# A change to a kernel

A Trainium2 kernel in raw Bass. Each change is traced through the code before it is run; then its result is given, and at the end why.

## The inputs

From the reference program:

~~~python
kernel_name = 'mk_adj_resnorm_d2_adj_r2_e32a69'
~~~

The reference program's inputs, by name, type and shape:

~~~text
x: float32 [4096, 256]
adj: bool [4096, 4096]
L0_gnn_masked_x: float32 [4096, 256]
L0_gnn_Wlq: float32 [256, 256]
L0_gnn_Wlk: float32 [256, 256]
L0_gnn_Wlv: float32 [256, 256]
L0_gnn_blv: float32 [256]
L0_gnn_Wgq: float32 [256, 256]
L0_gnn_Wgk: float32 [256, 256]
L0_gnn_Wgv: float32 [256, 256]
L0_gnn_bgv: float32 [256]
L0_gnn_Wes: float32 [256, 1]
L0_gnn_Wev: float32 [256, 256]
L0_gnn_bev: float32 [256]
L1_gnn_Wq: float32 [256, 256]
L1_gnn_Wk: float32 [256, 256]
L1_gnn_Wv: float32 [256, 256]
~~~

## The kernel

This version passes the check below. Parts that the changes do not touch are left out, as marked.

~~~python
from contextlib import ExitStack
import concourse.bass as bass
from concourse import mybir
F32 = mybir.dt.float32
F32R = mybir.dt.float32r
BF16 = mybir.dt.bfloat16
U8 = mybir.dt.uint8
U16 = mybir.dt.uint16
ALU = mybir.AluOpType
ACT = mybir.ActivationFunctionType
AX = mybir.AxisListType
P = 128
N = 4096
D = 256
H = D // P
TILES = N // P
PAIRS = TILES // 2
CHUNK = 1024
CHUNKS = N // CHUNK
BANK = 512
GROUP = 4
GROUPS = TILES // GROUP
RING = 3
SLAB = 4
SCALE = float(D) ** -0.5
EPS = 1e-5
MASKED = (-1e9, -1e30)
# ... lines 28 to 45 stand in the diff
    with eng.Fori(1 - layer, count) as i:
        body(i)
def wait_used(eng, sem, value):
    if not isinstance(value, int) or value > 0:
        eng.wait_ge(sem, value)
def steps(eng, layer, step):
    first = Tile(layer, 0, 0)
    step(None, first, first.after(1))
    def body(pair):
        for par in range(2):
            cur = Tile(layer, pair, par)
# ... lines 57 to 64 stand in the diff
            return ctx.enter_context(nc.semaphore(name))
        size = {F32: 4, F32R: 4, BF16: 2, U8: 1, U16: 2}
        top = [-(-nc.sbuf_base // 32) * 32]
        def place(name, shape, dt, at=None):
            nbytes = size[dt]
            for d in shape[1:]:
                nbytes *= d
            where = top if at is None else at
            t = nc.alloc_sbuf_tensor_at(name, shape, dt, offset=where[0])
            where[0] += -(-nbytes // 32) * 32
            return t
        keys_hi = place("keys_hi", [P, H, N], F32R)
        keys_lo = place("keys_lo", [P, H, N], F32R)
        values_at = list(top)
        values = place("values", [P, TILES, 2 * D], F32R)
        probs_at = list(top)
        probs = place("probs", [P, 2, N], F32)
        ring_at = list(top)
        pt_hi = place("pt_hi", [P, RING, BANK], F32R)
# ... lines 84 to 91 stand in the diff
        edge_v = place("edge_v", [P, 2, D], F32)
# ... lines 93 to 95 left out
        w_ev = place("w_ev", [P, 2, H, D], F32R)
        w_q = place("w_q", [P, 2, H, D], F32R)
        ident = place("ident", [P, P], F32)
        u_bc = place("u_bc", [P, D], F32)
        wes_bc = place("wes_bc", [P, D], F32)
        gv_bc = place("gv_bc", [P, D], F32)
        bev_bc = place("bev_bc", [P, D], F32)
# ... lines 103 to 112 left out
        rstd = place("rstd", [P, 1], F32)
# ... lines 114 to 129 stand in the diff
        x_bar = place("x_bar", [P, H, P], F32, ring_at)
        gk = place("gk", [P, H, P], F32, ring_at)
        x_total = place("x_total", [P, H], F32, ring_at)
        ones_f = place("ones_f", [P, P], F32, ring_at)
        raw = {w: place(f"raw_{w}", [P, H, D], F32, values_at)
# ... lines 135 to 139 left out
        ps_scores = [psum(f"ps_scores{i}", CHUNK) for i in range(2)]
# ... lines 141 to 157 stand in the diff
        stored = [sem(f"stored{i}") for i in range(2)]
        const_set = sem("const_set")
        ident_set = sem("ident_set")
# ... lines 161 to 178 stand in the diff
        rt_mm = sem("rt_mm")
        rt_hi = sem("rt_hi")
        rt_lo = sem("rt_lo")
        q_mm = sem("q_mm")
        q_hi = sem("q_hi")
        q_lo = sem("q_lo")
        edge_mm = sem("edge_mm")
        edge_set = sem("edge_set")
        global_dot = sem("global_dot")
        edge_dot = sem("edge_dot")
        scores_mm = sem("scores_mm")
        mask_set = sem("mask_set")
# ... lines 191 to 193 left out
        pt_mm = sem("pt_mm")
# ... lines 195 to 199 left out
        epi_step = sem("epi_step")
# ... lines 201 to 207 stand in the diff
        @block.sync
# ... lines 209 to 243 stand in the diff
                    sp.dma_start(rows_max[:, t.par], masked_x[bass.ds(t.n * P, P), :]).then_inc(s, 16)
                    sp.dma_start(rows_res[:, t.par], x[bass.ds(t.n * P, P), :]).then_inc(s, 16)
                else:
                    sp.dma_start(rows_max[:, t.par], x1_pairs[bass.ds(t.pair * P, P), t.par * D:(t.par + 1) * D]
                                 ).then_inc(s, 16)
            def load_adj(t):
                sp.dma_start(adj8[:, t.par * N:(t.par + 1) * N], a["adj"][bass.ds(t.n * P, P), :]
                             ).then_inc(adj_in[t.par], 16)
            def load_adj_t(t, c):
# ... lines 253 to 294 stand in the diff
            pool.wait_ge(const_set, 1)
            nc.gpsimd.affine_select(out=ident[:], in_=ident[:], compare_op=ALU.not_equal, fill=1.0, base=0,
                                    pattern=[[-1, P]], channel_multiplier=1).then_inc(ident_set, 1)
            nc.gpsimd.memset(ones_f[:], 1.0).then_inc(ones_set, 1)
            nc.gpsimd.memset(f32(ones[:]), 1.0).then_inc(ones_set, 1)
# ... lines 300 to 302 left out
            def norm(t):
# ... lines 304 to 311 left out
                pool.wait_ge(normed, t.n + 1)
                if t.layer == 0:
                    to = x1[bass.ds(t.n * P, P), :]
                else:
                    to = out_pairs[bass.ds(t.pair * P, P), t.par * D:(t.par + 1) * D]
                nc.gpsimd.dma_start(to, out_rows[:, t.par]).then_inc(stored[t.par], 16)
            def step(cur, nxt, far):
# ... lines 319 to 331 stand in the diff
        @block.tensor
        def _(pe):
            def split_mm(dst, lhs, rhs, start=True, stop=True):
                terms = [(h, i, j) for h in range(H) for i, j in ((0, 0), (0, 1), (1, 0))]
                for n, (h, i, j) in enumerate(terms):
                    last = nc.tensor.matmul(dst, lhs(i, h), rhs(j, h), start=start and n == 0,
                                            stop=stop and n == len(terms) - 1)
                return last
            def transpose_w(dst, w):
                for h in range(H):
                    for k in range(H):
                        last = nc.tensor.transpose(dst[:, h * D + k * P:h * D + k * P + P],
# ... lines 344 to 352 stand in the diff
                for k in range(H):
                    last = nc.tensor.matmul(ps_scores[0][:, h * D:(h + 1) * D], raw["Wq"][:, k, h * P:(h + 1) * P],
                                            raw["Wk"][:, k, :], start=k == 0, stop=k == H - 1)
            last.then_inc(setup_mm, 1)
            pe.wait_ge(setup_lo, 2)
            for h in range(H):
                for k in range(H):
                    last = nc.tensor.matmul(ps_scores[1][:, h * D:(h + 1) * D], wlq_t[:, k, h * P:(h + 1) * P],
                                            wlk_t[:, k, :], start=k == 0, stop=k == H - 1)
# ... lines 362 to 417 stand in the diff
                last.then_inc(scores_mm, 1)
            def prob_transposes(t, g):
                if g % 2 == 0:
                    pe.wait_ge(exped, t.n * CHUNKS + (g // 2 + 1))
                for b in range(GROUP):
                    col = (g * GROUP + b) * P
                    last = nc.tensor.transpose(ps_t[g % 2][:, b * P:(b + 1) * P], probs[:, t.par, col:col + P],
                                               ident[:])
                last.then_inc(pt_mm, 1)
            def values_product(t, g):
                for b in range(GROUP):
# ... lines 429 to 431 left out
                    last = nc.tensor.matmul(ps_out[:, 0:D], pt_lo[:, g % RING, sl], values[:, j, 0:D],
                                            start=False, stop=j == TILES - 1, skip_group_check=True)
# ... lines 434 to 457 stand in the diff
                        pe.wait_ge(pt_lo_set, cur.n * GROUPS + (g + 1))
                        if g + 2 < GROUPS:
                            prob_transposes(cur, g + 2)
# ... lines 461 to 473 stand in the diff
                            last = nc.tensor.matmul(ps_proj[:, h * P:(h + 1) * P], wgk[:, k, h * P:(h + 1) * P],
                                                    x_bar[:, k], start=k == 0, stop=k == H - 1)
                    last.then_inc(global_mm, 1)
                    for k in range(H):
                        last = nc.tensor.matmul(ps_out[:, 0:D], x_bar[:, k], wgv[:, k], start=k == 0, stop=k == H - 1)
                    last.then_inc(global_mm, 1)
                    pe.wait_ge(global_set, 1)
                    for k in range(H):
# ... lines 482 to 498 stand in the diff
            act.wait_ge(setup_mm, 3)
            hi(wgq_t[:], ps_out[:]).then_inc(setup_hi, 1)
            act.wait_ge(setup_mm, 4)
            hi(w_v1[:, 0], ps_proj[:]).then_inc(setup_hi, 1)
            act.wait_ge(setup_mm, 5)
# ... lines 504 to 524 stand in the diff
                        act.wait_ge(adj_in[t.par], t.layer_loads())
# ... lines 526 to 529 left out
                nc.scalar.activation(mask[:, c], src, ACT.Copy, scale=-MASKED[t.layer], bias=MASKED[t.layer]
                                     ).then_inc(mask_set, 1)
            def next_mask(t, c):
                act.wait_ge(masked, t.n * CHUNKS + (c + 1 - CHUNKS))
                mask_chunk(t, c)
            def exp_chunk(t, c):
# ... lines 536 to 541 left out
                chunk = probs[:, t.par, c * CHUNK:(c + 1) * CHUNK]
# ... lines 543 to 553 stand in the diff
                    wait_used(act, out_read, t.n)
                else:
# ... lines 556 to 582 stand in the diff
                    exp_chunk(nxt, 1)
# ... lines 584 to 599 stand in the diff
            def lo(dst, src, hi_half):
                return nc.vector.tensor_tensor(dst, src, f32(hi_half), ALU.subtract)
            dve.wait_ge(setup_mm, 1)
            nc.vector.tensor_copy(wlq_t[:], ps_t[0][:]).then_inc(setup_lo, 1)
            dve.wait_ge(setup_mm, 2)
            nc.vector.tensor_copy(wlk_t[:], ps_t[1][:]).then_inc(setup_lo, 1)
            dve.wait_ge(setup_hi, 3)
            lo(w_v[:, 1], raw["Wlv"][:], w_v[:, 0]).then_inc(setup_lo, 1)
            lo(w_ev[:, 1], raw["Wev"][:], w_ev[:, 0]).then_inc(setup_lo, 1)
            lo(blv_lo[:], blv[:], blv_hi[:]).then_inc(setup_lo, 1)
            dve.wait_ge(setup_hi, 5)
            lo(w_v1[:, 1], ps_proj[:], w_v1[:, 0]).then_inc(setup_lo, 1)
            dve.wait_ge(setup_hi, 6)
            lo(w_q1[:, 1], ps_scores[0][:, 0:BANK], w_q1[:, 0]).then_inc(setup_lo, 1)
# ... lines 614 to 641 stand in the diff
                                            ).then_inc(mean_step, 1)
                dve.wait_ge(global_mm, 1)
                nc.vector.tensor_copy(gk[:], ps_proj[:, 0:D]).then_inc(global_set, 1)
                dve.wait_ge(biases_in, 16 * 5)
                dve.wait_ge(global_mm, 2)
                nc.vector.tensor_tensor(gv_bc[:], ps_out[:, 0:D], gv_bc[:], ALU.add).then_inc(global_set, 1)
                dve.wait_ge(global_mm, 3)
# ... lines 649 to 655 stand in the diff
                                                   scalar=0.0, op0=ALU.mult, op1=ALU.add,
# ... lines 657 to 673 stand in the diff
                                               in1=mask[:, c], scale=1.0, scalar=-3e38, op0=ALU.add, op1=ALU.max,
                                               accum_out=row_max[:, t.par, c:c + 1]).then_inc(masked, 1)
            def set_max(t):
                dve.wait_ge(masked, t.n * CHUNKS + CHUNKS)
                wait_used(dve, exped, t.n * CHUNKS - CHUNKS)
                nc.vector.tensor_reduce(neg_max[:, t.par:t.par + 1], row_max[:, t.par, 0:6 if t.layer == 0 else 5],
                                        AX.X, ALU.max, negate=True).then_inc(max_set, 1)
# ... lines 681 to 683 left out
            def epilogue(t):
# ... lines 685 to 726 left out
                dve.drain()
# ... lines 728 to 742 stand in the diff
                if nxt is not None:
                    mask_scores(nxt, 3)
# ... lines 745 to 761 stand in the diff
                    dve.wait_ge(w1_out, 32)
                else:
# ... lines 764 to 771 stand in the diff
        'L1_gnn_Wk', 'L1_gnn_Wv']
# ... lines 773 to 788 left out
~~~

## The check

Each version is built for the chip and then run in the instruction-level simulator with its race detector on. The run must end, and the outputs must be finite and agree with the reference within bounds. A version can fail by a data race, a semaphore race, a deadlock, NaN or inf, wrong values, a read of memory that it has not written, or a refusal by the build. The simulator fills memory that was never written with NaN and refuses most reads of bytes that still belong to an earlier tile.

## Change 1, to the kernel above

~~~diff
--- before.py
+++ after.py
@@ -28,18 +28,28 @@
 FLOOR = -1e29
 TINY = 1e-30
 EPI_STEPS = (7, 3)
-BODY = 2 * SLAB
+UNIT = 2
+UNITS = TILES // UNIT
+BODY = 2 * SLAB // UNIT
 class Tile:
     def __init__(self, layer, pair, par):
         self.layer, self.pair, self.par = layer, pair, par
         self.n = pair * 2 + (TILES * layer + par)
+        self.m = pair + PAIRS * layer
     def after(self, k):
         q = self.par + k
         return Tile(self.layer, self.pair + q // 2, q % 2)
     def loads(self, dmas=1):
-        return (self.pair + (PAIRS * self.layer + 1)) * (16 * dmas)
+        return (self.m + 1) * (16 * dmas)
     def layer_loads(self, dmas=1):
         return (self.pair + 1) * (16 * dmas)
+class Unit:
+    def __init__(self, layer, i, b):
+        self.layer, self.i, self.b, self.slot = layer, i, b, b % 2
+        self.u = i * BODY + b
+        self.n = i * BODY + (UNITS * layer + b)
+    def after(self):
+        return Unit(self.layer, self.i + (self.b + 1) // BODY, (self.b + 1) % BODY)
 def loop(eng, layer, count, body):
     if layer == 0:
         body(0)
@@ -57,8 +67,18 @@
             step(cur, cur.after(1), cur.after(2))
     loop(eng, layer, PAIRS - 1, body)
     cur = Tile(layer, PAIRS - 1, 0)
-    step(cur, cur.after(1), None)
+    step(cur, cur.after(1), Tile(1, 0, 0) if layer == 0 else None)
     step(cur.after(1), None, None)
+def units(eng, layer, step):
+    step(Unit(layer, 0, 0), None)
+    def body(i):
+        for b in range(BODY):
+            u = Unit(layer, i, b)
+            step(u.after(), u)
+    loop(eng, layer, UNITS // BODY - 1, body)
+    for b in range(BODY):
+        u = Unit(layer, UNITS // BODY - 1, b)
+        step(u.after() if b < BODY - 1 else None, u)
 def adj_resnorm(nc, a, out):
     with ExitStack() as ctx:
         def sem(name):
@@ -84,8 +104,8 @@
         pt_lo = place("pt_lo", [P, RING, BANK], F32R)
         adj8 = place("adj8", [P, 2 * N], U8)
         mask = place("mask", [P, CHUNKS, CHUNK], BF16)
-        q_split = place("q_split", [P, 2, 2, H, P], F32R)
-        r_split = place("r_split", [P, 2, 2, H, P], F32R)
+        q_split = place("q_split", [P, 2, H, 2 * P], F32R)
+        r_split = place("r_split", [P, 2, H, 2 * P], F32R)
         rows_q = place("rows_q", [P, 2, D], F32)
         rows_max = place("rows_max", [P, 2, D], F32)
         rows_res = place("rows_res", [P, 2, D], F32)
@@ -114,16 +134,15 @@
         minus_half = place("minus_half", [P, 1], F32)
         eps = place("eps", [P, 1], F32)
         w_v = place("w_v", [P, 2, H, D], F32R, probs_at)
+        slab = place("slab", [P, 2, SLAB, D], F32, probs_at)
+        x_hi = place("x_hi", [P, 2, H, UNIT * P], F32R, probs_at)
+        x_lo = place("x_lo", [P, 2, H, UNIT * P], F32R, probs_at)
         w_v1 = place("w_v1", [P, 2, H, D], F32R, probs_at)
         w_q1 = place("w_q1", [P, 2, H, D], F32R, probs_at)
-        slab = place("slab", [P, 2, SLAB, D], F32, probs_at)
-        x_hi = place("x_hi", [P, 2, H, P], F32R, probs_at)
-        x_lo = place("x_lo", [P, 2, H, P], F32R, probs_at)
         blv = place("blv", [1, D], F32, probs_at)
         blv_hi = place("blv_hi", [1, D], F32R, probs_at)
         blv_lo = place("blv_lo", [1, D], F32R, probs_at)
         ones = place("ones", [1, P], F32R, probs_at)
-        x_sums = place("x_sums", [P, TILES, H], F32, probs_at)
         wgk = place("wgk", [P, H, D], F32, ring_at)
         wgv = place("wgv", [P, H, D], F32, ring_at)
         wgq_t = place("wgq_t", [P, H, D], F32, ring_at)
@@ -141,17 +160,18 @@
         ps_t = [psum(f"ps_t{i}", BANK) for i in range(2)]
         ps_out = psum("ps_out", BANK)
         ps_proj = psum("ps_proj", BANK)
-        ps_value = [ps_scores[0][:, 0:D], ps_scores[1][:, 0:D]]
+        ps_value = [ps_scores[s][:, 0:BANK] for s in range(2)]
+        ps_sum = [ps_out[:, 0:1], ps_scores[0][:, BANK:BANK + 1]]
         x1 = nc.dram_tensor("x1_rows", (N, D), F32).ap()
         w1_kept = nc.dram_tensor("w1_kept", (2, P, 2 * H * D), F32).ap()
         x1_pairs = x1.rearrange("(n two) d -> n (two d)", two=2)
         out_pairs = out.rearrange("(n two) d -> n (two d)", two=2)
         adj16 = a["adj"].bitcast(U16)
         masked_x, x = a["L0_gnn_masked_x"], a["x"]
-        weights_in = sem("weights_in")
+        weights_in = [sem(f"weights_in{i}") for i in range(2)]
         biases_in = sem("biases_in")
         slab_in = [sem(f"slab_in{i}") for i in range(2)]
-        rows_q_in = [sem(f"rows_q_in{i}") for i in range(2)]
+        rows_q_in = sem("rows_q_in")
         rows_res_in = [[sem(f"rows_res_in{l}{i}") for i in range(2)] for l in range(2)]
         adj_in = [sem(f"adj_in{i}") for i in range(2)]
         adj_t_in = [sem(f"adj_t_in{c}") for c in range(CHUNKS)]
@@ -161,18 +181,20 @@
         ones_set = sem("ones_set")
         floor_set = sem("floor_set")
         w1_out = sem("w1_out")
-        w1_in = sem("w1_in")
+        w_v1_in = sem("w_v1_in")
+        w_q1_in = sem("w_q1_in")
         setup_mm = sem("setup_mm")
         setup_hi = sem("setup_hi")
         setup_lo = sem("setup_lo")
         xt_mm = sem("xt_mm")
         xt_hi = sem("xt_hi")
         xt_lo = sem("xt_lo")
-        xt_kept = sem("xt_kept")
+        keys_hi_set = sem("keys_hi_set")
+        keys_lo_set = sem("keys_lo_set")
         value_mm = sem("value_mm")
         value_hi = sem("value_hi")
         value_lo = sem("value_lo")
-        x_summed = sem("x_summed")
+        sums_read = sem("sums_read")
         mean_step = sem("mean_step")
         global_mm = sem("global_mm")
         global_set = sem("global_set")
@@ -201,7 +223,6 @@
         stats_set = sem("stats_set")
         var_step = sem("var_step")
         normed = sem("normed")
-        values_flat = values[:].rearrange("p t d -> p (t d)")
         def f32(t):
             return t.bitcast(F32)
         block = ctx.enter_context(nc.Block())
@@ -209,35 +230,28 @@
         def _(sp):
             def w_rows(w):
                 return w.rearrange("(h p) d -> p h d", p=P)
-            for w in ("Wlq", "Wlk", "Wgq", "Wlv", "Wev"):
-                sp.dma_start(raw[w][:], w_rows(a["L0_gnn_" + w])).then_inc(weights_in, 16)
-            for w in ("Wq", "Wk", "Wv"):
-                sp.dma_start(raw[w][:], w_rows(a["L1_gnn_" + w])).then_inc(weights_in, 16)
-            sp.dma_start(blv[:], a["L0_gnn_blv"].rearrange("(o d) -> o d", o=1)).then_inc(weights_in, 16)
+            for w in ("Wlq", "Wlk"):
+                sp.dma_start(raw[w][:], w_rows(a["L0_gnn_" + w])).then_inc(weights_in[0], 16)
+            for w in ("Wgq", "Wlv", "Wev"):
+                sp.dma_start(raw[w][:], w_rows(a["L0_gnn_" + w])).then_inc(weights_in[1], 16)
+            for w in ("Wv", "Wq", "Wk"):
+                sp.dma_start(raw[w][:], w_rows(a["L1_gnn_" + w])).then_inc(weights_in[1], 16)
+            sp.dma_start(blv[:], a["L0_gnn_blv"].rearrange("(o d) -> o d", o=1)).then_inc(weights_in[1], 16)
             def load_slabs(layer, rows, end, start=0):
                 view = rows.rearrange("(g s p) d -> g p s d", s=SLAB, p=P)
                 for g in range(start, end):
                     if g >= 2:
-                        sp.wait_ge(xt_mm, TILES * layer + SLAB * (g - 1))
+                        sp.wait_ge(xt_mm, UNITS * layer + SLAB // UNIT * (g - 1))
+                    if layer == 1:
+                        for par in range(2):
+                            sp.wait_ge(stored[par], 16 * (SLAB // 2) * (g + 1))
                     sp.dma_start(slab[:, g % 2], view[g]).then_inc(slab_in[g % 2], 16)
-            flat = "p k h d -> p (k h d)"
-            load_slabs(0, x, 2)
-            sp.wait_ge(setup_lo, 7)
-            sp.dma_start(w1_kept[0], f32(w_v1[:]).rearrange(flat)).then_inc(w1_out, 16)
-            sp.dma_start(w1_kept[1], f32(w_q1[:]).rearrange(flat)).then_inc(w1_out, 16)
-            load_slabs(0, x, TILES // SLAB, 2)
-            sp.dma_start(wgk[:], w_rows(a["L0_gnn_Wgk"])).then_inc(biases_in, 16)
-            sp.dma_start(wgv[:], w_rows(a["L0_gnn_Wgv"])).then_inc(biases_in, 16)
-            for t, name in ((gv_bc, "bgv"), (bev_bc, "bev")):
-                row = a["L0_gnn_" + name].rearrange("(o d) -> o d", o=1)
-                sp.dma_start(t[:], row.to_broadcast([P, D])).then_inc(biases_in, 16)
-            sp.dma_start(wes_bc[:], a["L0_gnn_Wes"].rearrange("d o -> o d").to_broadcast([P, D])).then_inc(biases_in, 16)
             def load_rows_q(t):
                 if t.layer == 0:
-                    sp.dma_start(rows_q[:, t.par], masked_x[bass.ds(t.n * P, P), :]).then_inc(rows_q_in[t.par], 16)
+                    rows = masked_x[bass.ds(t.pair * (2 * P), 2 * P), :].rearrange("(t p) d -> p t d", p=P)
                 else:
-                    sp.dma_start(rows_q[:, t.par], x1_pairs[bass.ds(t.pair * P, P), t.par * D:(t.par + 1) * D]
-                                 ).then_inc(rows_q_in[t.par], 16)
+                    rows = x1_pairs[bass.ds(t.pair * P, P), :].rearrange("p (t d) -> p t d", d=D)
+                sp.dma_start(rows_q[:], rows).then_inc(rows_q_in, 16)
             def load_rows_res(t):
                 s = rows_res_in[t.layer][t.par]
                 if t.layer == 0:
@@ -253,42 +267,55 @@
                 sp.dma_start_transpose(adj8.bitcast(U16)[:, c * CHUNK:(c + 1) * CHUNK],
                                        adj16[c * CHUNK:(c + 1) * CHUNK, bass.ds(t.pair * P, P)]
                                        ).then_inc(adj_t_in[c], 16)
-            for layer in range(2):
-                first = Tile(layer, 0, 0)
-                if layer == 1:
-                    sp.wait_ge(mask_set, CHUNKS * TILES)
-                    for c in range(CHUNKS):
-                        load_adj_t(first, c)
-                    for par in range(2):
-                        sp.wait_ge(stored[par], 16 * PAIRS)
+            def step(cur, nxt, far):
+                if far is not None:
+                    if far.layer == 0:
+                        if cur is not None:
+                            sp.wait_ge(mask_set, far.n * CHUNKS - CHUNKS)
+                        load_adj(far)
+                    elif far.par == 0:
+                        sp.wait_ge(mask_set, far.n * CHUNKS)
+                        for c in range(CHUNKS):
+                            load_adj_t(far, c)
+                    if far.par == 0:
+                        sp.wait_ge(rt_mm, far.m)
+                        if cur.layer == 0:
+                            sp.wait_ge(global_dot, far.n)
+                            sp.wait_ge(edge_dot, far.n)
+                        if far.layer != cur.layer:
+                            for par in range(2):
+                                sp.wait_ge(stored[par], 16)
+                        load_rows_q(far)
+                if nxt is not None and cur is not None:
+                    wait_used(sp, normed, nxt.n - 1)
+                    load_rows_res(nxt)
+                if far is not None and cur is not None and far.layer != cur.layer:
                     sp.wait_ge(w1_out, 32)
-                    sp.dma_start(f32(w_v[:]).rearrange(flat), w1_kept[0]).then_inc(w1_in, 16)
-                    sp.dma_start(f32(w_q[:]).rearrange(flat), w1_kept[1]).then_inc(w1_in, 16)
-                    load_slabs(1, x1, TILES // SLAB)
-                load_rows_q(first)
-                load_rows_res(first)
-                if layer == 0:
-                    load_adj(first)
-                def step(cur, nxt, far):
-                    if far is not None:
-                        if layer == 0:
-                            if cur is not None:
-                                sp.wait_ge(mask_set, far.n * CHUNKS - CHUNKS)
-                            load_adj(far)
-                        elif far.par == 0:
-                            sp.wait_ge(mask_set, far.n * CHUNKS)
-                            for c in range(CHUNKS):
-                                load_adj_t(far, c)
-                        if cur is not None or layer == 1:
-                            sp.wait_ge(rt_mm, far.n - 1)
-                        if cur is not None and layer == 0:
-                            sp.wait_ge(global_dot, far.n - 1)
-                            sp.wait_ge(edge_dot, far.n - 1)
-                        load_rows_q(far)
-                    if nxt is not None and cur is not None:
-                        wait_used(sp, normed, nxt.n - 1)
-                        load_rows_res(nxt)
-                steps(sp, layer, step)
+                    sp.wait_ge(q_mm, PAIRS)
+                    sp.dma_start(f32(w_q[:]).rearrange(flat), w1_kept[1]).then_inc(w_q1_in, 16)
+            flat = "p k h d -> p (k h d)"
+            first = Tile(0, 0, 0)
+            load_rows_q(first)
+            load_slabs(0, x, 2)
+            sp.wait_ge(setup_lo, 7)
+            sp.dma_start(w1_kept[0], f32(w_v1[:]).rearrange(flat)).then_inc(w1_out, 16)
+            sp.dma_start(w1_kept[1], f32(w_q1[:]).rearrange(flat)).then_inc(w1_out, 16)
+            load_slabs(0, x, TILES // SLAB, 2)
+            sp.dma_start(wgk[:], w_rows(a["L0_gnn_Wgk"])).then_inc(biases_in, 16)
+            sp.dma_start(wgv[:], w_rows(a["L0_gnn_Wgv"])).then_inc(biases_in, 16)
+            for t, name in ((gv_bc, "bgv"), (bev_bc, "bev")):
+                row = a["L0_gnn_" + name].rearrange("(o d) -> o d", o=1)
+                sp.dma_start(t[:], row.to_broadcast([P, D])).then_inc(biases_in, 16)
+            sp.dma_start(wes_bc[:], a["L0_gnn_Wes"].rearrange("d o -> o d").to_broadcast([P, D])).then_inc(biases_in, 16)
+            load_rows_res(first)
+            load_adj(first)
+            steps(sp, 0, step)
+            first = Tile(1, 0, 0)
+            sp.wait_ge(pt_mm, (TILES - 1) * GROUPS)
+            sp.dma_start(f32(w_v[:]).rearrange(flat), w1_kept[0]).then_inc(w_v1_in, 16)
+            load_slabs(1, x1, TILES // SLAB)
+            load_rows_res(first)
+            steps(sp, 1, step)
         @block.gpsimd
         def _(pool):
             nc.gpsimd.memset(ident[:], 0.0).then_inc(const_set, 1)
@@ -319,13 +346,12 @@
                 if cur is not None:
                     norm(cur)
             for layer in range(2):
-                def body(i):
-                    for b in range(BODY):
-                        j, s = i * BODY + b, b % 2
-                        pool.wait_ge(xt_lo, j + (TILES * layer + 1))
-                        nc.gpsimd.tensor_copy(keys_hi[:, :, bass.ds(j * P, P)], f32(x_hi[:, s])).then_inc(xt_kept, 1)
-                        nc.gpsimd.tensor_copy(keys_lo[:, :, bass.ds(j * P, P)], f32(x_lo[:, s])).then_inc(xt_kept, 1)
-                loop(pool, layer, TILES // BODY, body)
+                def keep_lo(t, v):
+                    if t is not None:
+                        pool.wait_ge(xt_lo, t.n + 1)
+                        nc.gpsimd.tensor_copy(keys_lo[:, :, bass.ds(t.u * (UNIT * P), UNIT * P)], f32(x_lo[:, t.slot])
+                                              ).then_inc(keys_lo_set, 1)
+                units(pool, layer, keep_lo)
                 steps(pool, layer, step)
             for par in range(2):
                 pool.wait_ge(stored[par], 2 * 16 * PAIRS)
@@ -344,9 +370,10 @@
                                                    w[:, k, h * P:(h + 1) * P], ident[:])
                 return last
             pe.wait_ge(ident_set, 1)
-            pe.wait_ge(weights_in, 16 * 9)
+            pe.wait_ge(weights_in[0], 16 * 2)
             transpose_w(ps_t[0], raw["Wlq"]).then_inc(setup_mm, 1)
             transpose_w(ps_t[1], raw["Wlk"]).then_inc(setup_mm, 1)
+            pe.wait_ge(weights_in[1], 16 * 7)
             transpose_w(ps_out, raw["Wgq"]).then_inc(setup_mm, 1)
             transpose_w(ps_proj, raw["Wv"]).then_inc(setup_mm, 1)
             for h in range(H):
@@ -362,56 +389,70 @@
             last.then_inc(setup_mm, 1)
             pe.wait_ge(setup_lo, 8)
             pe.wait_ge(ones_set, 2)
-            def key_transposes(layer, i, b):
-                if b % SLAB == 0:
-                    pe.wait_ge(slab_in[b // SLAB], (i + (TILES // SLAB // 2 * layer + 1)) * 16)
+            def key_transposes(t):
+                s, first_tile = t.b * UNIT // SLAB, t.b * UNIT % SLAB
+                if first_tile == 0:
+                    pe.wait_ge(slab_in[s], (t.i + (TILES // SLAB // 2 * t.layer + 1)) * 16)
+                if t.layer == 0:
+                    begins = isinstance(t.u, int) and t.u == 0
+                    ends = isinstance(t.u, int) and t.u == UNITS - 1
+                    for b in range(UNIT):
+                        for h in range(H):
+                            nc.tensor.matmul(ps_sum[h], slab[:, s, first_tile + b, h * P:(h + 1) * P], ones_f[:, 0:1],
+                                             start=begins and b == 0, stop=ends and b == UNIT - 1,
+                                             skip_group_check=True)
                 for h in range(H):
-                    last = nc.tensor.transpose(ps_t[b % 2][:, h * P:(h + 1) * P],
-                                               slab[:, b // SLAB, b % SLAB, h * P:(h + 1) * P], ident[:])
+                    for b in range(UNIT):
+                        rows = slab[:, s, first_tile + b, h * P:(h + 1) * P]
+                        last = nc.tensor.transpose(ps_t[t.slot][:, (h * UNIT + b) * P:(h * UNIT + b + 1) * P], rows,
+                                                   ident[:])
                 last.then_inc(xt_mm, 1)
-            def value_product(layer, i, b):
-                s = b % 2
-                wait_used(pe, value_lo, i * BODY + (TILES * layer + max(b - 1, 0)))
-                last = split_mm(ps_value[s], lambda k, h: (x_hi, x_lo)[k][:, s, h],
-                                lambda k, h: w_v[:, k, h], stop=layer == 1)
-                if layer == 0:
-                    nc.tensor.matmul(ps_value[s], ones[:], blv_hi[:], start=False, stop=False)
-                    last = nc.tensor.matmul(ps_value[s], ones[:], blv_lo[:], start=False, stop=True)
+            def value_product(v):
+                s = v.slot
+                pe.wait_ge(xt_lo, v.n + 1)
+                if v.layer or not isinstance(v.u, int) or v.u >= 2:
+                    pe.wait_ge(value_lo, v.n - 1)
+                for b in range(UNIT):
+                    dst = ps_value[s][:, b * D:(b + 1) * D]
+                    last = split_mm(dst, lambda k, h: (x_hi, x_lo)[k][:, s, h, b * P:(b + 1) * P],
+                                    lambda k, h: w_v[:, k, h], stop=v.layer == 1)
+                    if v.layer == 0:
+                        nc.tensor.matmul(dst, ones[:], blv_hi[:], start=False, stop=False)
+                        last = nc.tensor.matmul(dst, ones[:], blv_lo[:], start=False, stop=True)
                 last.then_inc(value_mm, 1)
-            def key_value_tiles(layer):
-                if layer:
-                    pe.wait_ge(w1_in, 32)
-                def body(i):
-                    for b in range(BODY + 1):
-                        if b < BODY:
-                            key_transposes(layer, i, b)
-                        if b >= 1:
-                            pe.wait_ge(xt_lo, i * BODY + (TILES * layer + b))
-                            value_product(layer, i, b - 1)
-                loop(pe, layer, TILES // BODY, body)
+            def key_value_unit(t, v):
+                if t is not None:
+                    key_transposes(t)
+                if v is not None:
+                    value_product(v)
             def query_transposes(t):
-                pe.wait_ge(rows_q_in[t.par], t.loads())
+                pe.wait_ge(rows_q_in, t.loads())
                 for h in range(H):
-                    last = nc.tensor.transpose(ps_proj[:, D + h * P:D + (h + 1) * P],
-                                               rows_q[:, t.par, h * P:(h + 1) * P], ident[:])
+                    for par in range(2):
+                        last = nc.tensor.transpose(ps_proj[:, (2 * h + par) * P:(2 * h + par + 1) * P],
+                                                   rows_q[:, par, h * P:(h + 1) * P], ident[:])
                 last.then_inc(rt_mm, 1)
             def query_product(t):
-                pe.wait_ge(rt_lo, t.n + 1)
+                pe.wait_ge(rt_lo, t.m + 1)
                 for half in range(H):
-                    last = split_mm(ps_proj[:, half * P:(half + 1) * P],
+                    last = split_mm(ps_proj[:, half * 2 * P:(half + 1) * 2 * P],
                                     lambda k, h: w_q[:, k, h, half * P:(half + 1) * P],
-                                    lambda k, h: r_split[:, t.par, k, h])
+                                    lambda k, h: r_split[:, k, h])
                 last.then_inc(q_mm, 1)
             def edge_values(t):
-                split_mm(ps_proj[:, 0:D], lambda k, h: r_split[:, t.par, k, h],
-                         lambda k, h: w_ev[:, k, h]).then_inc(edge_mm, 1)
+                pe.wait_ge(q_lo, t.m + 1)
+                for par in range(2):
+                    last = split_mm(ps_proj[:, par * D:(par + 1) * D],
+                                    lambda k, h: r_split[:, k, h, par * P:(par + 1) * P],
+                                    lambda k, h: w_ev[:, k, h])
+                last.then_inc(edge_mm, 1)
             def scores(t, c):
                 dst = ps_scores[c % 2]
                 for h in range(H):
                     for k, keys in ((0, keys_hi), (0, keys_lo), (1, keys_hi)):
                         for b in range(CHUNK // BANK):
                             col = c * CHUNK + b * BANK
-                            last = nc.tensor.matmul(dst[:, b * BANK:(b + 1) * BANK], q_split[:, t.par, k, h],
+                            last = nc.tensor.matmul(dst[:, b * BANK:(b + 1) * BANK], q_split[:, k, h, t.par * P:(t.par + 1) * P],
                                                     keys[:, h, col:col + BANK],
                                                     start=h == 0 and k == 0 and keys is keys_hi,
                                                     stop=h == H - 1 and k == 1, skip_group_check=True)
@@ -434,24 +475,22 @@
                 last.then_inc(pv_mm, 1)
             def step(cur, nxt, far):
                 for c in range(CHUNKS):
-                    if c == 3 and cur is not None:
-                        prob_transposes(cur, 0)
-                        prob_transposes(cur, 1)
+                    if c == 3:
+                        if far is not None and far.par == 0:
+                            pe.wait_ge(q_lo, far.m)
+                            if cur.layer == 0:
+                                pe.wait_ge(edge_set, far.n)
+                            query_transposes(far)
+                        if cur is not None:
+                            prob_transposes(cur, 0)
+                            prob_transposes(cur, 1)
                     if nxt is not None:
                         if c == 0:
-                            pe.wait_ge(q_lo, nxt.n + 1)
+                            pe.wait_ge(q_lo, nxt.m + 1)
                         if cur is not None or c >= 2 or nxt.layer:
                             pe.wait_ge(masked, nxt.n * CHUNKS + (c - 1))
                         scores(nxt, c)
-                    if far is not None and c == 0:
-                        pe.wait_ge(q_lo, far.n)
-                        if far.layer == 0 and cur is not None:
-                            pe.wait_ge(edge_set, cur.n + 1)
-                        query_transposes(far)
-                    if far is not None and c == 1:
-                        query_product(far)
                 if cur is None and nxt.layer == 0:
-                    pe.wait_ge(q_lo, far.n + 1)
                     edge_values(nxt)
                 if cur is not None:
                     for g in range(GROUPS):
@@ -461,13 +500,21 @@
                         if g == 0:
                             wait_used(pe, out_read, cur.n)
                         values_product(cur, g)
-                        if g == 3 and nxt is not None and nxt.layer == 0:
-                            pe.wait_ge(q_lo, (far or nxt).n + 1)
+                        if g == 1 and far is not None and far.par == 0:
+                            if far.layer != cur.layer:
+                                pe.wait_ge(w_q1_in, 16)
+                            query_product(far)
+                        if g == 3 and nxt is not None and nxt.par == 0 and nxt.layer == 0:
                             edge_values(nxt)
+            first = Tile(0, 0, 0)
+            query_transposes(first)
+            query_product(first)
             for layer in range(2):
-                key_value_tiles(layer)
+                if layer:
+                    pe.wait_ge(w_v1_in, 16)
+                units(pe, layer, key_value_unit)
                 if layer == 0:
-                    pe.wait_ge(mean_step, 3)
+                    pe.wait_ge(mean_step, H)
                     pe.wait_ge(biases_in, 16 * 5)
                     for h in range(H):
                         for k in range(H):
@@ -482,17 +529,15 @@
                         last = nc.tensor.matmul(ps_t[0][:, 0:D], gk[:, k], wgq_t[:, k], start=k == 0, stop=k == H - 1)
                     last.then_inc(global_mm, 1)
                     pe.wait_ge(global_set, 3)
-                first = Tile(layer, 0, 0)
-                query_transposes(first)
-                query_product(first)
-                pe.wait_ge(xt_kept, 2 * TILES * (layer + 1))
-                pe.wait_ge(value_lo, TILES * (layer + 1))
+                pe.wait_ge(keys_hi_set, UNITS * (layer + 1))
+                pe.wait_ge(keys_lo_set, UNITS * (layer + 1))
+                pe.wait_ge(value_lo, UNITS * (layer + 1))
                 steps(pe, layer, step)
         @block.scalar
         def _(act):
             def hi(dst, src, **kw):
                 return nc.scalar.activation(dst, src, ACT.Copy, **kw)
-            act.wait_ge(weights_in, 16 * 9)
+            act.wait_ge(weights_in[1], 16 * 7)
             hi(w_v[:, 0], raw["Wlv"][:]).then_inc(setup_hi, 1)
             hi(w_ev[:, 0], raw["Wev"][:]).then_inc(setup_hi, 1)
             hi(blv_hi[:], blv[:]).then_inc(setup_hi, 1)
@@ -504,21 +549,19 @@
             hi(w_q1[:, 0], ps_scores[0][:, 0:BANK]).then_inc(setup_hi, 1)
             act.wait_ge(setup_mm, 6)
             hi(w_q[:, 0], ps_scores[1][:, 0:BANK], scale=SCALE).then_inc(setup_hi, 1)
-            def key_values(layer):
-                def body(i):
-                    for b in range(BODY + 1):
-                        n = i * BODY + (TILES * layer + b)
-                        if b < BODY:
-                            act.wait_ge(xt_mm, n + 1)
-                            used = i * BODY + (TILES * layer + max(b - 1, 0))
-                            wait_used(act, xt_kept, used * 2)
-                            wait_used(act, value_mm, used)
-                            hi(x_hi[:, b % 2], ps_t[b % 2][:, 0:D]).then_inc(xt_hi, 1)
-                        if b >= 1:
-                            act.wait_ge(value_mm, n)
-                            hi(values_flat[:, bass.ds((i * BODY + (b - 1)) * (2 * D), D)], ps_value[(b - 1) % 2]
-                               ).then_inc(value_hi, 1)
-                loop(act, layer, TILES // BODY, body)
+            def unit_values(v, k):
+                return values[:, bass.ds(v.u * UNIT, UNIT), k * D:(k + 1) * D]
+            def key_value_unit(t, v):
+                if t is not None:
+                    act.wait_ge(xt_mm, t.n + 1)
+                    if t.layer or not isinstance(t.u, int) or t.u >= 2:
+                        act.wait_ge(value_mm, t.n - 1)
+                    hi(x_hi[:, t.slot], ps_t[t.slot][:]).then_inc(xt_hi, 1)
+                    act.wait_ge(xt_hi, t.n + 1)
+                    hi(keys_hi[:, :, bass.ds(t.u * (UNIT * P), UNIT * P)], f32(x_hi[:, t.slot])).then_inc(keys_hi_set, 1)
+                if v is not None:
+                    act.wait_ge(value_mm, v.n + 1)
+                    hi(unit_values(v, 0), ps_value[v.slot]).then_inc(value_hi, 1)
             def mask_chunk(t, c):
                 if t.layer == 0:
                     if c == 0:
@@ -543,11 +586,11 @@
                 nc.scalar.activation(chunk, chunk, ACT.Exp, bias=neg_max[:, t.par:t.par + 1],
                                      accum_out=sums[:, t.par, c:c + 1]).then_inc(exped, 1)
             def query_rows_hi(t):
-                act.wait_ge(rt_mm, t.n + 1)
-                hi(r_split[:, t.par, 0], ps_proj[:, D:2 * D]).then_inc(rt_hi, 1)
+                act.wait_ge(rt_mm, t.m + 1)
+                hi(r_split[:, 0], ps_proj[:]).then_inc(rt_hi, 1)
             def query_hi(t):
-                act.wait_ge(q_mm, t.n + 1)
-                hi(q_split[:, t.par, 0], ps_proj[:, 0:D]).then_inc(q_hi, 1)
+                act.wait_ge(q_mm, t.m + 1)
+                hi(q_split[:, 0], ps_proj[:]).then_inc(q_hi, 1)
             def prob_hi(t, g):
                 act.wait_ge(pt_mm, t.n * GROUPS + (g + 1))
                 if g < RING:
@@ -556,27 +599,31 @@
                     act.wait_ge(pv_mm, t.n * GROUPS + (g + 1 - RING))
                 hi(pt_hi[:, g % RING], ps_t[g % 2][:]).then_inc(pt_hi_set, 1)
             def step(cur, nxt, far):
+                queries = far is not None and far.par == 0
+                masks = far is not None and (cur is None or far.layer == cur.layer)
                 if cur is not None:
                     exp_chunk(cur, 2)
                     exp_chunk(cur, 3)
-                if far is not None:
+                if masks:
+                    next_mask(far, 0)
+                    next_mask(far, 1)
+                if queries:
                     query_rows_hi(far)
-                    next_mask(far, 0)
-                    query_hi(far)
-                    next_mask(far, 1)
                 if cur is not None:
                     prob_hi(cur, 0)
                     prob_hi(cur, 1)
-                if far is not None:
+                if masks:
                     next_mask(far, 2)
                 if cur is not None:
                     prob_hi(cur, 2)
-                if far is not None:
+                if masks:
                     next_mask(far, 3)
                 if cur is not None:
                     prob_hi(cur, 3)
                 if nxt is not None:
                     exp_chunk(nxt, 0)
+                if queries:
+                    query_hi(far)
                 if cur is not None:
                     prob_hi(cur, 4)
                 if nxt is not None:
@@ -584,16 +631,17 @@
                 if cur is not None:
                     for g in range(5, GROUPS):
                         prob_hi(cur, g)
+                if cur is not None and nxt is None and cur.layer == 0:
+                    for c in range(CHUNKS):
+                        next_mask(Tile(1, 0, 0), c)
+            first = Tile(0, 0, 0)
+            query_rows_hi(first)
+            query_hi(first)
             for layer in range(2):
-                key_values(layer)
-                first = Tile(layer, 0, 0)
-                for c in range(CHUNKS):
-                    if layer:
-                        next_mask(first, c)
-                    else:
+                units(act, layer, key_value_unit)
+                if layer == 0:
+                    for c in range(CHUNKS):
                         mask_chunk(first, c)
-                query_rows_hi(first)
-                query_hi(first)
                 steps(act, layer, step)
         @block.vector
         def _(dve):
@@ -614,28 +662,22 @@
             dve.wait_ge(setup_hi, 7)
             nc.vector.scalar_tensor_tensor(out=w_q[:, 1], in0=ps_scores[1][:, 0:BANK], scalar=SCALE,
                                            in1=f32(w_q[:, 0]), op0=ALU.mult, op1=ALU.subtract).then_inc(setup_lo, 1)
-            def key_values(layer):
-                def body(i):
-                    for b in range(BODY + 1):
-                        n = i * BODY + (TILES * layer + b)
-                        if b < BODY:
-                            dve.wait_ge(xt_hi, n + 1)
-                            if layer == 0:
-                                nc.vector.tensor_reduce(x_sums[:, bass.ds(i * BODY + b, 1), :].rearrange("p o h -> p (o h)"),
-                                                        ps_t[b % 2][:, 0:D].rearrange("p (h j) -> p h j", h=H),
-                                                        AX.X, ALU.add).then_inc(x_summed, 1)
-                            lo(x_lo[:, b % 2], ps_t[b % 2][:, 0:D], x_hi[:, b % 2]).then_inc(xt_lo, 1)
-                        if b >= 1:
-                            dve.wait_ge(value_hi, n)
-                            at = (i * BODY + (b - 1)) * (2 * D)
-                            lo(values_flat[:, bass.ds(at + D, D)], ps_value[(b - 1) % 2],
-                               values_flat[:, bass.ds(at, D)]).then_inc(value_lo, 1)
-                loop(dve, layer, TILES // BODY, body)
+            def unit_values(v, k):
+                return values[:, bass.ds(v.u * UNIT, UNIT), k * D:(k + 1) * D]
+            def key_value_unit(t, v):
+                if t is not None:
+                    dve.wait_ge(xt_hi, t.n + 1)
+                    if t.layer or not isinstance(t.u, int) or t.u >= 2:
+                        dve.wait_ge(keys_lo_set, t.n - 1)
+                    lo(x_lo[:, t.slot], ps_t[t.slot][:], x_hi[:, t.slot]).then_inc(xt_lo, 1)
+                if v is not None:
+                    dve.wait_ge(value_hi, v.n + 1)
+                    lo(unit_values(v, 1), ps_value[v.slot], unit_values(v, 0)).then_inc(value_lo, 1)
             def global_terms():
-                dve.wait_ge(x_summed, TILES)
-                nc.vector.tensor_reduce(x_total[:], x_sums[:].rearrange("p j h -> p h j"), AX.X, ALU.add
-                                        ).then_inc(mean_step, 1)
-                dve.wait_ge(mean_step, 1)
+                dve.wait_ge(xt_mm, UNITS)
+                for h in range(H):
+                    nc.vector.tensor_copy(x_total[:, h:h + 1], ps_sum[h]).then_inc(sums_read, 1)
+                dve.wait_ge(sums_read, H)
                 dve.wait_ge(ones_set, 1)
                 for h in range(H):
                     nc.vector.tensor_scalar(x_bar[:, h], ones_f[:], x_total[:, h:h + 1], 1.0 / N, ALU.mult, ALU.mult
@@ -649,7 +691,7 @@
                 nc.vector.tensor_scalar(u_bc[:], ps_t[0][:, 0:D], SCALE, None, ALU.mult).then_inc(global_set, 1)
                 dve.wait_ge(global_set, 3)
             def row_dots(t):
-                dve.wait_ge(rows_q_in[t.par], t.loads())
+                dve.wait_ge(rows_q_in, t.loads())
                 wait_used(dve, exped, t.n * CHUNKS + (1 - 2 * CHUNKS))
                 for k, vec, dot in ((0, u_bc, global_dot), (1, wes_bc, edge_dot)):
                     nc.vector.tensor_tensor_reduce(out=dot_out[:], in0=rows_q[:, t.par], in1=vec[:], scale=1.0,
@@ -657,17 +699,18 @@
                                                    accum_out=row_max[:, t.par, 4 + k:5 + k]).then_inc(dot, 1)
                     dve.wait_ge(dot, t.n + 1)
             def query_rows_lo(t):
-                dve.wait_ge(rt_hi, t.n + 1)
-                lo(r_split[:, t.par, 1], ps_proj[:, D:2 * D], r_split[:, t.par, 0]).then_inc(rt_lo, 1)
+                dve.wait_ge(rt_hi, t.m + 1)
+                lo(r_split[:, 1], ps_proj[:], r_split[:, 0]).then_inc(rt_lo, 1)
             def query_lo(t):
-                dve.wait_ge(q_hi, t.n + 1)
-                lo(q_split[:, t.par, 1], ps_proj[:, 0:D], q_split[:, t.par, 0]).then_inc(q_lo, 1)
+                dve.wait_ge(q_hi, t.m + 1)
+                lo(q_split[:, 1], ps_proj[:], q_split[:, 0]).then_inc(q_lo, 1)
             def edge_rows(t):
-                dve.wait_ge(edge_mm, t.n + 1)
-                nc.vector.tensor_tensor(edge_v[:, t.par], ps_proj[:, 0:D], bev_bc[:], ALU.add).then_inc(edge_set, 1)
+                dve.wait_ge(edge_mm, t.m + 1)
+                nc.vector.tensor_tensor(edge_v[:, t.par], ps_proj[:, t.par * D:(t.par + 1) * D], bev_bc[:], ALU.add
+                                        ).then_inc(edge_set, 1)
             def mask_scores(t, c):
                 count = dve.compute_val(t.n * CHUNKS + (c + 1))
-                dve.wait_ge(xt_kept, 2 * TILES * (t.layer + 1))
+                dve.wait_ge(keys_lo_set, UNITS * (t.layer + 1))
                 dve.wait_ge(mask_set, count)
                 dve.wait_ge(scores_mm, count)
                 nc.vector.tensor_tensor_reduce(out=probs[:, t.par, c * CHUNK:(c + 1) * CHUNK], in0=ps_scores[c % 2][:],
@@ -728,15 +771,14 @@
                 nc.vector.bn_aggr(mean_var[:, p], stats[:]).then_inc(stats_set, 1)
                 assert done[0] == EPI_STEPS[t.layer]
             def step(cur, nxt, far):
-                if far is not None:
-                    query_rows_lo(far)
+                queries = far is not None and far.par == 0
+                edges = nxt is not None and nxt.par == 0 and nxt.layer == 0
                 if nxt is not None:
                     mask_scores(nxt, 0)
                     mask_scores(nxt, 1)
-                if far is not None:
-                    query_lo(far)
-                if nxt is not None:
                     mask_scores(nxt, 2)
+                if queries:
+                    query_rows_lo(far)
                 if cur is not None:
                     prob_lo(cur, 0)
                     prob_lo(cur, 1)
@@ -745,17 +787,24 @@
                     set_max(nxt)
                 if far is not None and far.layer == 0:
                     row_dots(far)
-                if cur is None and nxt.layer == 0:
+                if cur is None and edges:
                     edge_rows(nxt)
+                    edge_rows(nxt.after(1))
                 if cur is not None:
                     for g in range(2, GROUPS):
                         prob_lo(cur, g)
-                        if g == 5 and nxt is not None and nxt.layer == 0:
+                        if g == 3 and queries:
+                            query_lo(far)
+                        if g == 5 and edges:
                             edge_rows(nxt)
                     epilogue(cur)
+                    if edges:
+                        edge_rows(nxt.after(1))
+            first = Tile(0, 0, 0)
+            query_rows_lo(first)
+            query_lo(first)
             for layer in range(2):
-                key_values(layer)
-                first = Tile(layer, 0, 0)
+                units(dve, layer, key_value_unit)
                 if layer == 0:
                     global_terms()
                     row_dots(first)
@@ -764,8 +813,6 @@
                     for par in range(2):
                         nc.vector.memset(row_max[:, par, 4:5], FLOOR).then_inc(floor_set, 1)
                     dve.wait_ge(floor_set, 2)
-                query_rows_lo(first)
-                query_lo(first)
                 steps(dve, layer, step)
 _INS = ['x', 'adj', 'L0_gnn_masked_x', 'L0_gnn_Wlq', 'L0_gnn_Wlk', 'L0_gnn_Wlv', 'L0_gnn_blv', 'L0_gnn_Wgq',
         'L0_gnn_Wgk', 'L0_gnn_Wgv', 'L0_gnn_bgv', 'L0_gnn_Wes', 'L0_gnn_Wev', 'L0_gnn_bev', 'L1_gnn_Wq',
~~~

### Trace

1. Hunks in order.
 - `UNIT=2`, `UNITS=16`, `BODY=4`; `Tile.m`, class `Unit`; `steps` passes `Tile(1,0,0)` as last `far` of layer 0; new `units`.
 - `q_split`, `r_split` hold one pair, same bytes; the `probs_at` overlay is reordered and `x_hi`/`x_lo` doubled.
 - `ps_value` becomes a full bank; `ps_sum` is column 0 of `ps_out` and column 512 of `ps_scores[0]`.
 - Semaphores: `weights_in` pair, single `rows_q_in`, `w_v1_in`/`w_q1_in`, `keys_hi_set`/`keys_lo_set`, `sums_read`.
 - SP: pairwise `rows_q`, layer 1 loads begun inside layer 0. Pool: copies only `keys_lo`.
 - PE: sum matmuls, two-tile units, pairwise query and edge products. ACT and DVE follow.

2. Overlay in bytes per partition. `w_v` 0-4096, `slab` to 12288, `x_hi` to 16384, `x_lo` to 20480, `w_v1` to 24576, `w_q1` to 28672, three `blv` rows to 31744, `ones` to 32256. `probs` is 32768, so it fits. `w_v`, `slab` and `x_hi` lie exactly in `probs[:, 0]`.

3. Setup. Group 1 of `weights_in` has Wgq, Wlv, Wev, Wv, Wq, Wk and blv, which is 7; PE and ACT wait 16*7. PE waits 32 for Wlq and Wlk. The counts agree.

4. `units` by hand. Layer 0 transposes u=0, body(0) does 1..4, `Fori(1,3)` does 5..12, the tail 13..15. `begins` is true only for u=0, `ends` only for the integer 15. Slab index b*2//4 gives 0,0,1,1, with waits `(i + 4*layer + 1)*16`: four loads per slot per layer. SP waits `xt_mm >= 16*layer + 2*(g-1)`, the two units of slab g-2.

5. Can a unit overwrite what another engine still reads? For u=2, ACT waits `value_mm >= 1`; value product 0 waited `xt_lo >= 1`, so DVE's read of `x_hi[0]` is over. DVE waits `keys_lo_set >= 1` before `x_lo[0]`, and its `xt_hi` wait carries PE's read. PE writes `ps_t[0]` for u=2 after value product 0 waited `xt_lo`. `ps_value[0]` for u=2 waits `value_lo >= 1`. Layer 1 begins with thresholds of 15, met by unit 14. ACT waits on `xt_hi` before its `keys_hi` copy. All closed.

6. PSUM accumulation. The two halves of `ps_value` each use start, but half 0 is complete when half 1 clears the bank's bits; the Trainium skill's PSUM page says only bits are cleared, not data. Do those starts clear `ps_sum[1]`? Column 512 is in the second bank of `ps_scores[0]`, while values use 0:512. `ps_out` holds nothing else in these units, and ACT's setup read of it precedes `setup_lo` 8. The operands are F32 slab [128,128] and `ones_f[:,0:1]`; PE waits `ones_set >= 2`. The result is a feature sum per partition, the layout `x_total[:, h]` needs.

7. Reading the sums: DVE waits `xt_mm >= 16`, whose increment follows the last sum matmul; the TensorE page says matmuls complete in program order. Value product 15 uses `ps_scores[1]`, so no bank is shared. `sums_read` reaches 2, then `mean_step` reaches H=2, the new PE threshold. Only then does PE overwrite `ps_out` and `ps_proj`, and DVE's earlier `query_lo(first)` precedes those increments.

8. `ps_proj` and the single-slot splits. At cur=0, far=2, PE waits `q_lo >= 1` and `edge_set >= 2` before the transposes at c=3. ACT and DVE read it, `query_product` waits `rt_lo >= 2`, and then hi and lo follow. `q_split` still serves tile 1 in its second half: is it overwritten early? ACT's `query_hi` waits `q_mm`, which PE raises at g=1, after all scores of tile 1. At cur=1, `edge_values(2)` waits `q_lo >= 2` and reads `r_split` before the next transposes. `edge_rows(2)` runs at g=5, `edge_rows(3)` after `epilogue(1)`, which used slot 1 of `edge_v`; lines 685-726 are omitted, so other readers cannot be seen.

9. `rows_q` reuse. For far=2, SP waits `rt_mm >= 1`, `global_dot >= 2` and `edge_dot >= 2`, covering tiles 0 and 1. For far=30 it is 15, 30, 30; for `Tile(1,0,0)` it is m=16 and n=32. Loads are 17*16 there, the seventeenth DMA. Tile 1 of a pair satisfies the same `rows_q_in` threshold because one DMA brings both.

10. Is there a cycle in an even step? PE does scores 0..2 needing only earlier masks, then query transposes. ACT has passed masks 0 and 1 of far, which need `masked` of nxt chunks 0 and 1. DVE masks 0..2 before `query_rows_lo`. PE's `scores(nxt,3)` needs `masked` of nxt chunks 0 and 1. ACT's `next_mask(far,3)` needs DVE's chunk 3, which comes after `prob_lo` 1 and so after `prob_hi` 1, already issued. `query_product` at g=1 needs `rt_lo`; ACT takes `query_hi` before `prob_hi` 4; DVE takes `query_lo` after `prob_lo` 3. Each wait is met by earlier work.

11. Layer change. At cur=30 SP needs `mask_set >= 128`, given in the step for cur=29, then stores of tiles 0 and 1 for `x1_pairs` rows 0..127. PE at g=1 waits `w_q1_in`; SP reaches that DMA after `normed >= 30` and `q_mm >= 16`, both independent of this g. The `w_q` overwrite follows its last layer 0 reader. ACT builds masks of tile 32 at the end of step 31 after `masked` reaches 125..128.

12. Early `w_v` and slab loads wait `pt_mm >= 248 = 31*8`, so tile 30's probabilities are read. Tile 31 uses the upper half, untouched until `x_lo`, whose writer waits through PE. Slab g waits stores of `32*(g+1)` per parity, tiles up to 4g+3. Are intermediate `stored` thresholds unambiguous? The DMA page warns when two DMAs share a semaphore in flight; the waits guarding `out_rows` reuse lie in omitted lines, so no printed fault follows. Slab 7 waits for tile 31, which Pool and DVE finish before their layer 1 units.

13. Layer 1 start: PE waits `keys_hi_set`, `keys_lo_set` and `value_lo` at 32 before scores; DVE waits `keys_lo_set >= 32` before writing `probs`. The readers of the staging are covered.

14. Weighing: no printed line shows a fault. The riskiest new access is the `w_v`/`slab` load over `probs[:, 0]` while tile 31 still runs; `sp.wait_ge(pt_mm, (TILES - 1) * GROUPS)` closes it. The residue is the intermediate `stored` waits and omitted epilogue lines. The forecast is a pass.

Verdict before the run: it passes the check (chance of passing: 77 in 100).

### Result

The version passed the check.

## Why change 1 passed

A near version failed with a data race:

~~~text
RaceCondition: Single-core race (core 0)
WRITE(slab_87) without proper synchronization with prior op READ(slab_87) which is PE instruction #53, but this WRITE is only synchronized with PE instructions through #52. The current op is SDMA packets on HWDGE queue of SP (qSPDynamicHW) engines 0,1,2,3,4,5,6,7,8,9,10,11,12,13,14,15 (#14 on engine 0).
Prior Instruction I-707 :  PE Matmult out=[dt.float32@ps_out_set:[[512, 128], [1, 1]]] in=[dt.float32@ones_f_102_set:[[128, 128], [1, 1]], dt.float32@slab_87_set+512:[[2048, 128], [1, 128]]] start_tensor_calc=False stop_tensor_calc=False tile_size=(128, 128) tile_position=(0, 0) 
[cut]
~~~

From that version to this one (the hunks that bear on the fault; 3 others are left out):

~~~diff
--- before.py
+++ after.py
@@ -395,4 +394,12 @@
                 if first_tile == 0:
                     pe.wait_ge(slab_in[s], (t.i + (TILES // SLAB // 2 * t.layer + 1)) * 16)
+                if t.layer == 0:
+                    begins = isinstance(t.u, int) and t.u == 0
+                    ends = isinstance(t.u, int) and t.u == UNITS - 1
+                    for b in range(UNIT):
+                        for h in range(H):
+                            nc.tensor.matmul(ps_sum[h], slab[:, s, first_tile + b, h * P:(h + 1) * P], ones_f[:, 0:1],
+                                             start=begins and b == 0, stop=ends and b == UNIT - 1,
+                                             skip_group_check=True)
                 for h in range(H):
                     for b in range(UNIT):
@@ -401,14 +408,4 @@
                                                    ident[:])
                 last.then_inc(xt_mm, 1)
-            def row_sums(t):
-                s, first_tile = t.b * UNIT // SLAB, t.b * UNIT % SLAB
-                begins = isinstance(t.u, int) and t.u == 0
-                ends = isinstance(t.u, int) and t.u == UNITS - 1
-                for b in range(UNIT):
-                    for h in range(H):
-                        last = nc.tensor.matmul(ps_sum[h], slab[:, s, first_tile + b, h * P:(h + 1) * P], ones_f[:, 0:1],
-                                                start=begins and b == 0, stop=ends and b == UNIT - 1,
-                                                skip_group_check=True)
-                last.then_inc(x_summed, 1)
             def value_product(v):
                 s = v.slot
@@ -427,6 +424,4 @@
                 if t is not None:
                     key_transposes(t)
-                    if t.layer == 0:
-                        row_sums(t)
                 if v is not None:
                     value_product(v)
~~~

The fragile place is the reload of `slab`. In layer 0 the only wait that orders the slab DMA after PE's reads is `sp.wait_ge(xt_mm, UNITS * layer + SLAB // UNIT * (g - 1))`, so every PE read of the slab must come at or before the matmul that carries the increment. In this version the sum matmuls stand before the transposes in `key_transposes`, and `last.then_inc(xt_mm, 1)` sits on the last transpose. The TensorE skill page says matmuls complete in program order, so the count covers both kinds of read.

In the near version `row_sums(t)` ran after `key_transposes(t)` and raised only `x_summed`, which SP never waits for. The message fits: the write is ordered through PE instruction #52, while #53 reads the slab. #53 writes one column of `ps_out` from `slab_87_set+512`, which is element 512: slot 0, tile index 2, h=0. That is the first sum of the slab's second unit, likely unit 1 against the load for g=2, where the wait is `xt_mm` 2. #52 is likely that unit's last transpose.

The rule, a reload must be ordered after the last read, comes from the message; the missing order comes from the code. The `keys_lo_set` wait in `mask_scores`, which stands where the kernel before change 1 waited on `xt_kept`, concerns another buffer: PE's own wait before `steps`, carried by `scores_mm`, already ordered it. Dropping that wait alone: not run.

On a chip. No chip run of this version is shown, and a pass in the simulator leaves that open.

The trace in hindsight. The forecast was right. The recounts hold: 7 loads in the second weight group, 32256 of 32768 bytes, `pt_mm` 248, slab waits of 32*(g+1).

The deciding point is split. Step 4 counts the `xt_mm` wait for the two units but does not ask whether the sum reads are included. Step 7 states that the increment follows the last sum matmul, yet uses it only for DVE's read of `ps_sum`. Step 7 also omits value product 14, issued after the last sums; it writes the first bank of `ps_scores[0]`, and DVE has waited `value_hi` 16 before `global_terms`.

Steps 8 and 12 leaned on left-out lines for `edge_v` and `stored`; the result settles both for the checker only.

To carry over. When a new reader of a reloaded buffer is added to an engine, check that it is issued at or before the instruction whose increment releases the buffer to the DMA, not merely in the same function or unit.
